# Degree and inverse square root for the normalized Laplacian moved from full matrices to per-partition columns, with a reworked TensorE/VectorE exchange at the start of the kernel

A Trainium2 kernel in raw Bass, reviewed for correctness before it was run.

## The reference

~~~python
import numpy as np
import jax
import jax.numpy as jnp
def _softmax(x, axis=-1):
    return jax.nn.softmax(x, axis=axis)
def _gelu(x):
    return jax.nn.gelu(x, approximate=True)
def _silu(x):
    return jax.nn.silu(x)
def _sigmoid(x):
    return jax.nn.sigmoid(x)
def _layernorm(x, axis=-1, eps=1e-05):
    m = jnp.mean(x, axis=axis, keepdims=True)
    v = jnp.var(x, axis=axis, keepdims=True)
    return (x - m) / jnp.sqrt(v + eps)
def _scatter_add(tgt, idx, src, axis=0):
    return tgt.at[idx].add(src)
def _segment_sum(src, seg, n):
    return jax.ops.segment_sum(src, seg, n)
kernel_name = 'mk_adj_preln_d2_adj_r2_aa3cb6'
def setup_inputs(seed: int=0):
    np.random.seed(seed)
    _w = jnp.asarray
    def _rec_inputs():
        import jax
        import jax.numpy as jnp
        _gk = jax.random.key(seed)
        x = -0.0003929 + 0.9999 * jax.random.normal(jax.random.fold_in(_gk, 1), (128, 128, 128), jnp.float32)
        _w = (1.0 + jnp.arange(128, dtype=jnp.float32)) ** (-0.5)
        _w = _w / _w.mean()
        _pij = jnp.clip(0.125 * _w[:, None] * _w[None, :], 0.0, 1.0)
        _a = jax.random.uniform(jax.random.fold_in(_gk, 2), (128, 128)) < _pij
        _a = jnp.logical_or(_a, jnp.swapaxes(_a, -1, -2))
        _a = jnp.logical_or(_a, jnp.eye(128, dtype=bool))
        _af = _a.astype(jnp.float32)
        _d = jnp.maximum(_af.sum(-1), 1.0) ** (-0.5)
        _af = _af * _d[..., :, None] * _d[..., None, :]
        adj = _af
        return (x, adj)
    x, adj = _rec_inputs()
    def _L0_gnn_setup():
        import jax, jax.numpy as jnp
        import numpy as np
        B, N, D_IN, HID, D_OUT = (64, 512, 128, 128, 128)
        key = jax.random.key(seed)
        kf, ka, kw1, kw2 = jax.random.split(key, 4)
        features = jax.random.normal(kf, (B, N, D_IN), dtype=jnp.float32)
        A = jax.random.uniform(ka, (N, N), dtype=jnp.float32)
        A = 0.5 * (A + A.T)
        lim1 = float(np.sqrt(6.0 / (D_IN + HID)))
        lim2 = float(np.sqrt(6.0 / (HID + D_OUT)))
        W1 = jax.random.uniform(kw1, (D_IN, HID), minval=-lim1, maxval=lim1, dtype=jnp.float32)
        b1 = jnp.zeros((HID,), jnp.float32)
        W2 = jax.random.uniform(kw2, (HID, D_OUT), minval=-lim2, maxval=lim2, dtype=jnp.float32)
        b2 = jnp.zeros((D_OUT,), jnp.float32)
        return {'features': features, 'A': A, 'W1': W1, 'b1': b1, 'W2': W2, 'b2': b2}
    _L0_gnn_all = _L0_gnn_setup()
    _L0_gnn_in = {k: v for k, v in _L0_gnn_all.items() if k in ('W1', 'b1', 'W2', 'b2')}
    del _L0_gnn_all
    def _L1_gnn_setup():
        import jax, jax.numpy as jnp
        import numpy as np
        B, T, D, H = (64, 1024, 128, 128)
        MAX_SKIP = 4
        def _lstm_last(Wih, Whh, bih, bhh, xs):
            N, _, Hd = xs.shape
            bias = bih + bhh
            def step(carry, x_t):
                h, c = carry
                g = x_t @ Wih.T + h @ Whh.T + bias
                i, f, gg, o = jnp.split(g, 4, axis=-1)
                c = jax.nn.sigmoid(f) * c + jax.nn.sigmoid(i) * jnp.tanh(gg)
                h = jax.nn.sigmoid(o) * jnp.tanh(c)
                return ((h, c), None)
            init = (jnp.zeros((N, Hd), xs.dtype), jnp.zeros((N, Hd), xs.dtype))
            (h_last, _), _ = jax.lax.scan(step, init, jnp.swapaxes(xs, 0, 1))
            return h_last
        key = jax.random.key(seed)
        ks = jax.random.split(key, 8)
        s = 0.05
        x = jax.random.normal(ks[0], (B, T, D), jnp.float32)
        adj = jax.random.uniform(ks[1], (T, T), jnp.float32) / T
        Wg0 = jax.random.normal(ks[2], (D, H), jnp.float32) * s
        bg0 = jnp.zeros((H,), jnp.float32)
        Wg1 = jax.random.normal(ks[3], (H, H), jnp.float32) * s
        bg1 = jnp.zeros((H,), jnp.float32)
        Wih = jax.random.normal(ks[4], (MAX_SKIP, 4 * H, H), jnp.float32) * s
        Whh = jax.random.normal(ks[5], (MAX_SKIP, 4 * H, H), jnp.float32) * s
        bih = jax.random.normal(ks[6], (MAX_SKIP, 4 * H), jnp.float32) * s
        bhh = jax.random.normal(ks[7], (MAX_SKIP, 4 * H), jnp.float32) * s
        return dict(x=x, adj=adj, Wg0=Wg0, bg0=bg0, Wg1=Wg1, bg1=bg1, Wih=Wih, Whh=Whh, bih=bih, bhh=bhh)
    _L1_gnn_all = _L1_gnn_setup()
    _L1_gnn_in = {k: v for k, v in _L1_gnn_all.items() if k in ('Wg0', 'bg0', 'Wg1', 'bg1', 'Wih', 'Whh', 'bih', 'bhh')}
    del _L1_gnn_all
    return {'x': x, 'adj': adj, 'L0_gnn_W1': _L0_gnn_in['W1'], 'L0_gnn_b1': _L0_gnn_in['b1'], 'L0_gnn_W2': _L0_gnn_in['W2'], 'L0_gnn_b2': _L0_gnn_in['b2'], 'L1_gnn_Wg0': _L1_gnn_in['Wg0'], 'L1_gnn_bg0': _L1_gnn_in['bg0'], 'L1_gnn_Wg1': _L1_gnn_in['Wg1'], 'L1_gnn_bg1': _L1_gnn_in['bg1'], 'L1_gnn_Wih': _L1_gnn_in['Wih'], 'L1_gnn_Whh': _L1_gnn_in['Whh'], 'L1_gnn_bih': _L1_gnn_in['bih'], 'L1_gnn_bhh': _L1_gnn_in['bhh']}
def reference(x, adj, L0_gnn_W1, L0_gnn_b1, L0_gnn_W2, L0_gnn_b2, L1_gnn_Wg0, L1_gnn_bg0, L1_gnn_Wg1, L1_gnn_bg1, L1_gnn_Wih, L1_gnn_Whh, L1_gnn_bih, L1_gnn_bhh):
    import jax
    import jax.numpy as jnp
    def _L0_gnn_ref(features, A, W1, b1, W2, b2):
        import jax, jax.numpy as jnp
        import numpy as np
        B, N, D_IN, HID, D_OUT = (64, 512, 128, 128, 128)
        deg = jnp.sum(A, axis=0) + jnp.sum(A, axis=1) - jnp.diagonal(A)
        d_inv_sqrt = jnp.where(deg > 0, jax.lax.rsqrt(deg), 0.0)
        L = jnp.diag(deg) - A
        L_norm = d_inv_sqrt[:, None] * L * d_inv_sqrt[None, :]
        _, U = jnp.linalg.eigh(L_norm)
        agg = jnp.einsum('mn,bnd->bmd', U.T, features)
        h = jax.nn.relu(agg @ W1 + b1)
        out = h @ W2 + b2
        return jnp.einsum('nm,bmd->bnd', U, out)
    def _L1_gnn_ref(x, adj, Wg0, bg0, Wg1, bg1, Wih, Whh, bih, bhh):
        import jax, jax.numpy as jnp
        import numpy as np
        B, T, D, H = (64, 1024, 128, 128)
        MAX_SKIP = 4
        def _lstm_last(Wih, Whh, bih, bhh, xs):
            N, _, Hd = xs.shape
            bias = bih + bhh
            def step(carry, x_t):
                h, c = carry
                g = x_t @ Wih.T + h @ Whh.T + bias
                i, f, gg, o = jnp.split(g, 4, axis=-1)
                c = jax.nn.sigmoid(f) * c + jax.nn.sigmoid(i) * jnp.tanh(gg)
                h = jax.nn.sigmoid(o) * jnp.tanh(c)
                return ((h, c), None)
            init = (jnp.zeros((N, Hd), xs.dtype), jnp.zeros((N, Hd), xs.dtype))
            (h_last, _), _ = jax.lax.scan(step, init, jnp.swapaxes(xs, 0, 1))
            return h_last
        h = jax.nn.relu(jnp.einsum('ts,bsh->bth', adj, x @ Wg0 + bg0))
        h = jax.nn.relu(jnp.einsum('ts,bsh->bth', adj, h @ Wg1 + bg1))
        Bv, Tv, Hd = h.shape
        for p in range(1, MAX_SKIP + 1):
            nw = Tv // p
            wins = h[:, :nw * p, :].reshape(Bv * nw, p, Hd)
            last = _lstm_last(Wih[p - 1], Whh[p - 1], bih[p - 1], bhh[p - 1], wins)
            idx = jnp.arange(nw) * p + (p - 1)
            h = h.at[:, idx, :].set(last.reshape(Bv, nw, Hd))
        return h
    h = jnp.maximum(_layernorm(x, axis=-1), 0.0)
    x = x + _L0_gnn_ref(h, adj, L0_gnn_W1, L0_gnn_b1, L0_gnn_W2, L0_gnn_b2)
    h = jnp.maximum(_layernorm(x, axis=-1), 0.0)
    x = x + _L1_gnn_ref(h, adj, L1_gnn_Wg0, L1_gnn_bg0, L1_gnn_Wg1, L1_gnn_bg1, L1_gnn_Wih, L1_gnn_Whh, L1_gnn_bih, L1_gnn_bhh)
    return x
_drawn_inputs = setup_inputs
def setup_inputs(seed=0):
    import zlib
    import numpy as np
    out = dict(_drawn_inputs(seed))
    spreads = {'L0_gnn_b1': (0.0, 0.1),
     'L0_gnn_b2': (0.0, 0.1),
     'L1_gnn_bg0': (0.0, 0.8),
     'L1_gnn_bg1': (0.0, 0.8)}
    factors = {'L1_gnn_Wg0': 8.0,
     'L1_gnn_Wg1': 8.0,
     'L1_gnn_Wih': 8.0,
     'L1_gnn_Whh': 8.0,
     'L1_gnn_bih': 3.175,
     'L1_gnn_bhh': 3.223}
    for name, (base, spread) in spreads.items():
        noise = np.random.default_rng([zlib.crc32(name.encode()), seed]).standard_normal(out[name].shape)
        drawn = base * np.exp(spread * noise) if base else spread * noise
        out[name] = jnp.asarray(drawn.astype(out[name].dtype))
    for name, factor in factors.items():
        out[name] = (out[name] * factor).astype(out[name].dtype)
    return out
~~~

## The kernel before

This version passed the check below.

Parts that the change does not touch are left out, as marked.

~~~python
from contextlib import ExitStack
import concourse.bass as bass
from concourse import mybir
F32 = mybir.dt.float32
ALU = mybir.AluOpType
ACT = mybir.ActivationFunctionType
AX_X = mybir.AxisListType.X
N = 128
F = 16
LEAF = 16
LEVELS = 4
SPLITS = [[64], [32, 96], [16, 48, 80, 112]]
LANES = 2 * LEVELS
QR_SWEEPS = 16
DEFLATE = 8.0 * 2.0 ** -24
QR_EPS2 = (2.0 ** -24) ** 2
TINY = 1e-30
REGULAR = 1e-12
REFINES = 3
HELD = 4
BATCH, D = 128, 128
GB = 4
STREAMS = 4
ROUNDS = BATCH // (GB * STREAMS)
GW = GB * D
SKIPS = 4
LN_EPS = 1e-5
GATE_I, GATE_F, GATE_G, GATE_O = range(4)
HALF = GW // 2
GROUPS = BATCH // GB
RING = 8
FIRST = ROUNDS // 2 * STREAMS * GB
CELLS = [(1, 0, 0, N // 2), (1, 0, N // 2, N // 2)] + [(p, j, 0, N // p) for p in range(2, SKIPS + 1) for j in range(p)]
class Tally:
    def __init__(self, sem, base=0):
        self.sem, self.base, self.n = sem, base, 0
    def did(self, ins):
        ins.then_inc(self.sem, 1)
        self.n += 1
# ... lines 40 to 42 left out
def build(nc, t_in, out):
    with ExitStack() as ctx:
        def sb(name, shape, dt=F32):
            return ctx.enter_context(nc.sbuf_tensor(name, shape, dt))
        def sem(name):
            return ctx.enter_context(nc.semaphore(name))
        banks = [ctx.enter_context(nc.psum_tensor(f"bank{i}", [128, 512], F32)) for i in range(8)]
# ... lines 50 to 57 left out
        A = sb("A", [N, N])
        uB = sb("uB", [N, 2, N])
        UC = sb("UC", [N, N, 3])
# ... lines 61 to 68 left out
        PV = sb("PV", [N, 8 * GW])
        RC = sb("RC", [N, N * LANES])
        BIG = sb("BIG", [N, 8 * GW])
# ... lines 72 to 75 left out
        U = sb("U", [N, N])
        UT = sb("UT", [N, N])
        QT = sb("QT", [N, N])
        cnt = sb("cnt", [N, F])
        XG = sb("XG", [N, F])
        D4 = sb("D4", [N, LEVELS, N])
        EV = sb("EV", [N, LEVELS, N])
# ... lines 83 to 85 left out
        X = sb("X", [N, BATCH, D])
# ... lines 87 to 100 left out
        X_CHUNKS = 4
# ... lines 102 to 123 left out
        PARTS = sum(2 for _, j, _, _ in CELLS if j)
        MIX, LIN, ZED, CONV, CELL = range(5)
        TURN = CELL + len(CELLS)
        ORDER = [(LIN, i) for i in range(STREAMS)]             + [(n, i) for slot in range(ZED, TURN + 1) for pair, n in (((0, 1), slot), ((2, 3), slot - 1))
               for i in pair if n > LIN] + [(TURN + 1, i) for i in range(STREAMS)] + [(TURN, i) for i in (2, 3)]
        NORM_AT = [c for c, (p, j, _, _) in enumerate(CELLS) if p > 2 and j][:GB]
# ... lines 130 to 160 left out
        STEPS = N - 1
        ST, DEN, SGE1, SGE, K3, NHP, PT, R, ACOL = range(10, 19)
        MU = 8
        HUM, HU, HV, HG = range(20, 24)
# ... lines 165 to 174 left out
        LP = slice(0, 1)
# ... lines 176 to 199 left out
        QP = [ahead[:, (6 + c) * N:(7 + c) * N] for c in range(2)]
        QL = [ahead[:, (8 + c) * N:(9 + c) * N] for c in range(2)]
        DOUBLINGS = 6
        INV = 24
        CC, ZZ, LINKED, LF, SIGN, LFA, LFB, PARITY, TEST = 44, 47, 37, 50, 54, 55, 40, 36, 38
        LO, HI, H1, H2, LAM, SCALE = 18, 19, 33, 34, 35, 42
        PAIRS = N // 2
# ... lines 207 to 230 left out
        STAT_LAG = 2
        def stat_at(k):
            return max(0, k - STAT_LAG) + sum(k > 10 * (e + 1) for e in range(BATCH - STEPS + STAT_LAG))
        @block.sync
        def _(sp):
            sp.dma_start(adj[:], t_in["adj"]).then_inc(adj_in, 16)
            for c in range(X_CHUNKS):
                r = slice(c * BATCH // X_CHUNKS, (c + 1) * BATCH // X_CHUNKS)
# ... lines 239 to 260 left out
        def _(pool):
            p = Tally(consts)
            nc.gpsimd.memset(ones[:], 1.0).then_inc(pool_s, 1)
            pool.wait_ge(pool_s, 1)
            p.did(nc.gpsimd.affine_select(out=ident[:, 0:N], in_=ones[:], compare_op=ALU.is_equal, fill=0.0,
                                          base=0, pattern=[[-1, N]], channel_multiplier=1))
            p.did(nc.gpsimd.affine_select(out=below[:, 0:N], in_=ones[:], compare_op=ALU.is_gt, fill=0.0,
                                          base=0, pattern=[[-1, N]], channel_multiplier=1))
            p.did(nc.gpsimd.iota(iota_f[:], pattern=[[1, N]], base=0, channel_multiplier=0,
                                 allow_small_or_imprecise_dtypes=True))
            p.did(nc.gpsimd.iota(iota_p[:], pattern=[[1, 1]], base=0, channel_multiplier=1,
                                 allow_small_or_imprecise_dtypes=True))
            p.did(nc.gpsimd.iota(grid[:], pattern=[[1, F]], base=0, channel_multiplier=F,
                                 allow_small_or_imprecise_dtypes=True))
            p.did(nc.gpsimd.memset(leaf2[:], 1.0))
            p.did(nc.gpsimd.memset(sg, 1.0))
            p.did(nc.gpsimd.memset(half[:], 0.5))
            pool.wait_ge(consts, 8)
            pool.wait_ge(leaf_ready, 1)
            S = lambda i, n=1: sg[:, i:i + n]
            PAR, NEG1, HALF, P_, OG = 0, 2, 4, 14, 18
            q = Tally(pool_q)
            def op(ins):
                q.did(ins)
                q.last(pool)
            op(nc.gpsimd.memset(S(NEG1, 2), -1.0))
# ... lines 287 to 289 left out
            TT = nc.gpsimd.tensor_tensor
            TS = nc.gpsimd.tensor_scalar
            def go(ins):
                return q.did(ins)
            SQ, SE = pick[:, 1, 0:1], pick[:, 2, 0:1]
            go(TS(pick[:, 0, :], d16, 1.0 / LEAF, None, ALU.mult))
# ... lines 296 to 307 left out
            for k in range(QR_SWEEPS):
                go(TT(y16[:, 0:15], d16[:, 0:15], d16[:, 1:16], ALU.mult))
                op(TS(lift[:, 0:15], e16[:, 0:15], 1.0 / QR_EPS2, None, ALU.mult))
                op(TT(y16[:, 0:15], lift[:, 0:15], y16[:, 0:15], ALU.subtract))
                n_live = go(TS(tmp[:, 0:15], y16[:, 0:15], 0.0, None, ALU.is_gt))
                go(TS(runs[0][:, 0:14], y16[:, 1:15], 0.0, None, ALU.is_le))
                pool.wait_ge(pool_q, n_live)
# ... lines 315 to 327 left out
                pool.wait_ge(pool_q, n_p)
                op(TS(S(P_), S(P_), R_, TINY, ALU.add, ALU.add))
                op(TT(S(P_), S(P_), S(HALF), ALU.pow))
                op(TS(S(OG), S(OG), 1.0, S(P_), ALU.subtract, ALU.mult))
# ... lines 332 to 366 left out
                for w, span in ((1, e16), (2, span2), (4, span4), (8, span8)):
                    n_lift = go(TT(lift[:, w:], now[:, 0:LEAF + 1 - w], span[:, w - 1:LEAF], ALU.mult))
                    if w == 1:
                        go(TS(length, fresh, TINY, None, ALU.add))
                        now = length
                        pool.wait_ge(pool_q, n_lift + 1)
# ... lines 373 to 375 left out
                    pool.wait_ge(pool_q, n_len)
                go(TT(shrink[:, 1:LEAF], length[:, 1:LEAF], neg16[:, 1:LEAF], ALU.pow))
                op(TT(ratio[:, 0:LEAF - 1], e16[:, 0:LEAF - 1], length[:, 0:LEAF - 1], ALU.mult))
                n_gam = go(TT(gam, prod, shrink[:, 0:LEAF], ALU.mult))
                n_ratio = go(TT(ratio[:, 0:LEAF - 1], ratio[:, 0:LEAF - 1], shrink[:, 1:LEAF], ALU.mult))
                n_gain = go(TT(gain[:, 0:LEAF - 1], length[:, 2:], shrink[:, 1:LEAF], ALU.mult))
                pool.wait_ge(pool_q, n_gam)
                n_shift = go(TT(d16[:, 0:LEAF - 1], d16[:, 1:LEAF], gam[:, 0:LEAF - 1], ALU.add))
                pool.wait_ge(pool_q, n_gain)
                go(TT(e16[:, 0:LEAF - 1], ratio[:, 0:LEAF - 1], gain[:, 0:LEAF - 1], ALU.mult))
                pool.wait_ge(pool_q, n_shift)
                go(TT(d16[:, 0:LEAF - 1], d16[:, 0:LEAF - 1], gam[:, 1:LEAF], ALU.subtract))
                op(TT(d16[:, LEAF - 1:LEAF], SIG, gam[:, LEAF - 1:LEAF], ALU.add))
            TS(S(PAR), T0, 1.0, S(PAR), ALU.add, ALU.mult).then_inc(leaf_sign, 1)
            def L(i, n=1):
                return sc[:, i:i + n]
            pool.wait_ge(rs_in, 3)
            op(TT(L(ZZ, 3), L(ZZ, 3), L(INV + 1, 3), ALU.mult))
            go(TS(L(LINKED), L(ZZ), L(43), None, ALU.is_gt))
            go(TS(L(CC, 3), L(CC, 3), 0.0, None, ALU.is_lt))
            go(TS(L(LF), V4[:, 0, 0:1], 0.0, None, ALU.is_gt))
            op(TS(L(LF + 1), V4[:, 0, 0:1], 0.0, None, ALU.is_lt))
            op(TS(L(ZZ, 3), L(ZZ, 3), L(43), None, ALU.is_le))
            for l in (2, 1, 0):
                op(TS(L(LF, 2), L(LF, 2), L(CC + l), L(ZZ + l), ALU.subtract, ALU.mult))
                op(TS(L(LF, 2), L(LF, 2), 1.0, L(CC + l), ALU.mult, ALU.add))
            go(TT(L(LFA), L(LF), L(LF + 1), ALU.add))
            nc.gpsimd.tensor_tensor(L(LFB), L(LF), L(LF + 1), ALU.subtract).then_inc(rs_out, 1)
            q.last(pool)
            nc.gpsimd.tensor_scalar(L(LFA), L(LFA), -1.0, None, ALU.add).then_inc(rs_out, 1)
            pool.wait_ge(ln_var, 3)
            nc.gpsimd.tensor_tensor(ln[:, 2, FIRST:BATCH], ln[:, 1, FIRST:BATCH],
                                    half[:].to_broadcast([N, BATCH - FIRST]), ALU.pow).then_inc(last_dev, 1)
        @block.scalar
        def _(act):
            act.wait_ge(rs_in, 1)
            nc.scalar.activation(m[5][:], m[4][:], ACT.Sqrt).then_inc(rs_out, 1)
            def x_statistics(b):
                total, lower, at = ln[:, 0, b:b + 1], ln[:, 3, b:b + 1], X[:, b, :]
                if b % (BATCH // X_CHUNKS) == 0:
                    act.wait_ge(x_in[b // (BATCH // X_CHUNKS)], 16)
                nc.scalar.activation(QP[0], at, ACT.Copy, accum_out=total).then_inc(stats_done, 1)
                act.wait_ge(stats_done, 3 * b + 1)
                nc.scalar.activation(lower, total, ACT.Copy, scale=-1.0 / D).then_inc(stats_done, 1)
                act.wait_ge(stats_done, 3 * b + 2)
                nc.scalar.activation(QP[1], at, ACT.Square, bias=lower,
                                     accum_out=ln[:, 1, b:b + 1]).then_inc(stats_done, 1)
            for k in range(STEPS):
                t = k + 1
                act.wait_ge(s_ready, k + 1)
                nc.scalar.activation(two_sigma(k), banks[7][:, 1:2], ACT.Sqrt, scale=4.0).then_inc(sigma_ready, 1)
                nc.scalar.activation(half_x(k), banks[7][:, 0:1], ACT.Abs, scale=0.5).then_inc(sigma_ready, 1)
                nc.scalar.activation(S_(ST), banks[7][:, 1:2], ACT.Copy, bias=TINY).then_inc(sigma_ready, 1)
                act.wait_ge(a_ready, k + 1)
                nc.scalar.activation(S_(ACOL), A[:, t:t + 1], ACT.Copy, scale=below[:, t:t + 1]).then_inc(acol_ready, 1)
                if t + 1 < N:
                    act.wait_ge(xb_ready, k + 1)
                    nc.scalar.activation(uB[:, k % 2, t + 1:N], banks[0][:, t + 1:N], ACT.Copy).then_inc(row_ready, 1)
                act.wait_ge(sg_ready, k + 1)
                act.wait_ge(sigma_ready, 3 * k + 1)
                nc.scalar.activation(eB[:, k:k + 1], sign(k), ACT.Identity, scale=two_sigma(k)).then_inc(e_ready, 1)
                for b in range(stat_at(k), stat_at(k + 1)):
                    x_statistics(b)
            act.wait_ge(ln_var, 1)
            nc.scalar.activation(ln[:, 2, :], ln[:, 1, :], ACT.Sqrt).then_inc(ln_dev, 1)
            copy = ACT.Copy
            act.wait_ge(q_pe, 1)
            nc.scalar.activation(QA, banks[3][:, 0:N], copy).then_inc(q_act, 1)
            act.wait_ge(q_pe, 2)
            nc.scalar.activation(QI, banks[6][:, 0:N], copy).then_inc(q_act, 1)
            act.wait_ge(q_pe, 3)
            nc.scalar.activation(QU, banks[4][:, 0:N], copy).then_inc(q_act, 1)
            act.wait_ge(q_pe, 4)
# ... lines 449 to 466 left out
            act.wait_ge(ln_done, 1)
            scale = sc[:, SCALE:SCALE + 1]
            nc.scalar.activation(pair_step[:, 1:, 1, 1, 0:LEVELS], EV[:, :, 1:N - 2:2].rearrange("p l b -> p b l"),
                                 ACT.Square, scale=scale).then_inc(ln_dev, 1)
# ... lines 471 to 496 left out
            for g in range(GROUPS + 2):
# ... lines 498 to 501 left out
                if g >= 2:
                    first_keep(g - 2)
            act.wait_ge(rs_in, 2)
            nc.scalar.activation(sc[:, 24:28], sc[:, 20:24], ACT.Sqrt).then_inc(rs_out, 1)
            def batch(it, i, b):
                return it * (STREAMS * GB) + (i * GB + b)
# ... lines 508 to 513 left out
            for it in range(ROUNDS):
# ... lines 515 to 517 left out
                if it == ROUNDS - 2:
                    act.wait_ge(ln_var, 2)
                    nc.scalar.activation(ln[:, 2, 0:FIRST], ln[:, 1, 0:FIRST], ACT.Sqrt).then_inc(ln_dev, 1)
            act.wait_ge(ln_done, 2)
            nc.scalar.activation(act_scratch[:], ln[:, 2, 0:1], ACT.Sigmoid).then_inc(tables, 1)
# ... lines 523 to 525 left out
            def gates(it, c, i, qs):
                p, j, _, nw = CELLS[c]
                T = GB * nw
# ... lines 529 to 536 left out
            def cell_tanh(it, c, i):
                T = GB * CELLS[c][3]
# ... lines 539 to 558 left out
                        if more and c in NORM_AT:
                            normalize(it + 1, i, NORM_AT.index(c), h1_ready)
            half = ROUNDS // 2 - 1
            with nc.scalar.Fori(0, half) as it:
                second_layer(it, True)
            act.wait_ge(ln_done, 3)
            with nc.scalar.Fori(half, ROUNDS - 1) as it:
                second_layer(it, True)
            second_layer(ROUNDS - 1, False)
        B = [b[:, 0:N] for b in banks]
        M = [x[:] for x in m]
        @block.tensor
        def _(pe):
            n = [0]
            def mms(*jobs):
                n[0] += 1
                pe.wait_ge(to_pe, n[0])
                for j in jobs:
                    if len(j) == 2:
                        last = nc.tensor.transpose(j[0], j[1], ident[:, 0:N])
                    else:
                        last = nc.tensor.matmul(j[0], j[1], j[2], start=True, stop=True)
                last.then_inc(from_pe, 1)
            def householder(k):
                pe.wait_ge(x_ready, k + 1)
                t = k + 1
                x_wide = ident[:, N:N + 1].to_broadcast([N, N])
                u_c = UC[:, k, 2:3]
                nc.tensor.matmul(banks[7][:, 0:2], x_wide, ident[:, t:N + 1:N - t], start=True, stop=True).then_inc(s_ready, 1)
                if t + 1 < N:
                    nc.tensor.matmul(banks[0][:, t + 1:N], x_wide, ident[:, t + 1:N], start=True, stop=True).then_inc(xb_ready, 1)
                pe.wait_ge(u_ready, k + 1)
                pe.wait_ge(a_ready, k + 1)
                nc.tensor.matmul(banks[1][:, live(k)], u_c.to_broadcast([N, N]), A[:, live(k)],
                                 start=True, stop=True).then_inc(pb_ready, 1)
                nc.tensor.matmul(banks[2][:, 0:1], A[:], u_c, start=True, stop=True).then_inc(p_ready, 1)
            mms((B[3], ones[:], M[0]))
            mms((B[3], M[6]))
            for k in range(LEAF):
                householder(k)
            mms((B[3], ones[:], M[2]))
            for k in range(LEAF, STEPS):
                householder(k)
            mms((B[3], ones[:], M[2]), (B[4], Um, Um))
            pe.wait_ge(q_in, 1)
            nc.tensor.transpose(B[3], Q1, ident[:, 0:N]).then_inc(q_pe, 1)
            nc.tensor.matmul(B[6], Q1, ident[:, 0:N], start=True, stop=False)
            nc.tensor.matmul(B[6], ident[:, 0:N], ident[:, 0:N], start=False, stop=True).then_inc(q_pe, 1)
            nc.tensor.transpose(B[4], Um, ident[:, 0:N]).then_inc(q_pe, 1)
            nc.tensor.matmul(banks[5][:, 0:1], hB[:], ident[:, 0:1], start=True, stop=True).then_inc(q_pe, 1)
            for e in range(1, DOUBLINGS + 2):
                up, low = (QA, Q1) if e == 1 else (QP[(e - 1) % 2], QL[(e - 1) % 2])
                pe.wait_ge(q_act, powers_kept(e - 1) if e > 1 else 3)
                if e < DOUBLINGS:
                    nc.tensor.matmul(B[3], low, up, start=True, stop=True)
                if e <= DOUBLINGS:
                    nc.tensor.matmul(B[4], up, low, start=True, stop=True).then_inc(q_pe, 1)
                if e > 1:
                    pe.wait_ge(q_act, sum_kept(e - 2))
                    nc.tensor.matmul(B[6], low, QI, start=True, stop=False)
                    nc.tensor.matmul(B[6], ident[:, 0:N], QI, start=False, stop=True).then_inc(q_pe, 1)
            pe.wait_ge(q_act, sum_kept(DOUBLINGS))
            nc.tensor.matmul(B[3], QI, QU, start=True, stop=True).then_inc(q_pe, 1)
            pe.wait_ge(q_act, sum_kept(DOUBLINGS) + 1)
            nc.tensor.matmul(B[4], QU, QV, start=True, stop=False)
            nc.tensor.matmul(B[4], ident[:, 0:N], ident[:, 0:N], start=False, stop=True).then_inc(q_pe, 1)
            pe.wait_ge(weights_in, 16 * (2 * SKIPS + 10))
            for c in range(2 * SKIPS):
                if c >= 2:
                    pe.wait_ge(w_kept, c - 1)
                for q in range(4):
                    last = nc.tensor.transpose(banks[c % 2][:, q * D:(q + 1) * D], w_nat[:, c // SKIPS, c % SKIPS, q, :],
                                               ident[:, 0:N])
                last.then_inc(w_turned, 1)
            pe.wait_ge(w_kept, 2 * SKIPS)
            nc.tensor.transpose(banks[0][:, 0:N], adj[:], ident[:, 0:N])
            K = 4 * SKIPS
            nc.tensor.matmul(banks[0][:, N:N + K], bias_nat[:, 0, :], ident[0:K, 0:K], start=True, stop=False)
# ... lines 637 to 656 left out
            for g in range(GROUPS + 1):
                if g == 7:
                    for c in range(2):
                        pe.wait_ge(stv, c + 1)
                        ins = nc.tensor.matmul(banks[6][:, 0:1], BIG[:, c * N:(c + 1) * N], ones[:, 0:1],
                                               start=(c == 0), stop=(c == 1))
                    ins.then_inc(from_pe, 1)
                if g == GROUPS - HELD:
                    pe.wait_ge(tw, 2 * PAIRS - 1 + 7)
# ... lines 666 to 670 left out
            def also(*jobs):
                for j in jobs:
                    last = nc.tensor.matmul(j[0], j[1], j[2], start=True, stop=True)
                last.then_inc(from_pe, 1)
            def keep_clock(n):
                for _ in range(n):
                    nc.tensor.matmul(banks[0][:, 0:N], ones[:], ones[:], start=True, stop=True)
            mms((banks[6][:, 0:1], sc[:, 30:31].to_broadcast([N, N]), ones[:, 0:1]))
            mms((B[3], V4[:, 0, :]))
            pe.wait_ge(q_act, sum_kept(DOUBLINGS) + 2)
            mms((B[4], QT[:], M[1]))
            also((B[7], M[1], QT[:]), (banks[2][:, 0:1], QT[:], sc[:, 31:32]))
            for r in range(REFINES):
                mms((B[3], Lap[:], U[:]))
                also((B[5], U[:], U[:]))
                mms((B[6], ones[:], V4[:, 1, :]))
                mms((B[4], U[:], M[0]))
                mms((B[1], ones[:], M[2]))
                keep_clock(7 if r < REFINES - 1 else 3)
                if r == REFINES - 1:
                    mms((banks[0][:, 0:3 * N], ones[:], diag3))
                    pe.wait_ge(leaf_sign, 1)
                    also((banks[7][:, 0:1], ones[LP, :], sg[:, 0:1]))
                mms((B[3], UT[:], M[5]))
                also((B[2], M[5], UT[:]))
            mms((B[6], sc[:, 32:33].to_broadcast([N, N]), U[:]))
            also((banks[5][:, 0:1], U[:], sc[:, 32:33]))
            pe.wait_ge(eig_done, 1)
            for it in range(ROUNDS):
# ... lines 700 to 747 left out
            def cell(it, c, i):
                p, j, w0, nw = CELLS[c]
                T = GB * nw
# ... lines 751 to 788 left out
                    elif more:
                        mix(it + 1, i, True)
            for i in range(STREAMS):
                mix(0, i, False)
            with nc.tensor.Fori(0, ROUNDS - 1) as it:
                second_layer(it, True)
            second_layer(ROUNDS - 1, False)
        @block.vector
        def _(dve):
            t = Tally(v_)
            V = nc.vector
            asked, answered = [0], [0]
            def op(ins):
                t.did(ins)
                t.last(dve)
            def ask(ins):
                ins.then_inc(to_pe, 1)
                asked[0] += 1
                answered[0] += 1
                dve.wait_ge(from_pe, answered[0])
            def S(i, n=1):
                return sc[:, i:i + n]
            def total(dst, a, b, alu=ALU.add, junk=None):
                op(V.tensor_tensor_reduce(out=(m[9][:] if junk is None else junk), in0=a, in1=b, scale=1.0, scalar=0.0,
                                          op0=ALU.mult, op1=alu, accum_out=dst))
            I = ident[:, 0:N]
            op(V.memset(sc[:], 0.0))
            op(V.memset(eB[:], 0.0))
            op(V.memset(hB[:], 0.0))
            op(V.memset(UC[:], 0.0))
            op(V.memset(wrow[:], 0.0))
            dve.wait_ge(adj_in, 16)
            dve.wait_ge(consts, 8)
            op(V.tensor_reduce(S(1), adj[:], AX_X, ALU.add))
            total(S(2), adj[:], I)
            op(V.tensor_tensor(S(3), S(1), S(2), ALU.subtract))
            ask(V.scalar_tensor_tensor(out=M[0], in0=I, scalar=S(3), in1=adj[:], op0=ALU.mult, op1=ALU.add))
            op(V.tensor_copy(M[1], B[3]))
            op(V.tensor_scalar(M[3], M[1], 0.0, None, ALU.is_gt))
            V.tensor_scalar(M[4], M[1], TINY, None, ALU.max).then_inc(rs_in, 1)
            dve.wait_ge(rs_in, 1)
            dve.wait_ge(rs_out, 1)
            op(V.reciprocal(M[5], M[5]))
            op(V.tensor_tensor(M[2], M[5], M[5], ALU.mult))
            op(V.tensor_tensor(M[2], M[2], M[4], ALU.mult))
            op(V.tensor_scalar(M[2], M[2], -0.5, 1.5, ALU.mult, ALU.add))
            op(V.tensor_tensor(M[2], M[2], M[5], ALU.mult))
            op(V.tensor_tensor(M[4], M[2], M[3], ALU.mult))
            total(S(7), M[4], I)
            op(V.tensor_tensor(M[5], M[1], I, ALU.mult))
            op(V.tensor_tensor(M[5], M[5], adj[:], ALU.subtract))
            ask(V.scalar_tensor_tensor(out=M[6], in0=M[5], scalar=S(7), in1=M[4], op0=ALU.mult, op1=ALU.mult))
            op(V.tensor_tensor(Lap[:], M[6], B[3], ALU.add))
            op(V.tensor_scalar(Lap[:], Lap[:], 0.5, None, ALU.mult))
            op(V.tensor_tensor(ident[:, N:N + 1], Lap[:, 0:1], below[:, 0:1], ALU.mult))
            V.tensor_copy(A[:], Lap[:]).then_inc(a_ready, 1)
            V.tensor_copy(sc[:, 40:41], sc[:, 1:2]).then_inc(x_ready, 1)
            op(V.tensor_copy(UC[:, 0:N - 1, 0], below[:, 1:N]))
            h = Tally(hv)
            def step(ins):
                h.did(ins)
                return h.n
            def householder(k, before):
                t = k + 1
                nxt = slice(t, t + 1)
                uk = uB[:, k % 2]
                h_k = hB[:, k:k + 1]
                x_c = ident[:, N:N + 1]
                u_c = UC[:, k, 2:3]
                u_t = uk[:, nxt]
                sigma2, sg = two_sigma(k), sign(k)
                x_t = banks[7][:, 0:1]
                dve.wait_ge(sigma_ready, 3 * k + 1)
                dve.wait_ge(hv, before)
                V.scalar_tensor_tensor(out=u_c, in0=S(SGE), scalar=sigma2, in1=x_c,
                                       op0=ALU.mult, op1=ALU.add).then_inc(u_ready, 1)
                dve.wait_ge(sigma_ready, 3 * k + 3)
                V.tensor_scalar(sg, x_t, 0.0, 0.5, ALU.is_ge, ALU.subtract).then_inc(sg_ready, 1)
                n_den = step(V.scalar_tensor_tensor(out=S(DEN), in0=half_x(k), scalar=sigma2, in1=S(ST),
                                                    op0=ALU.mult, op1=ALU.add))
                dve.wait_ge(sg_ready, k + 1)
                n_ut = step(V.scalar_tensor_tensor(out=u_t, in0=sg, scalar=sigma2, in1=x_t, op0=ALU.mult, op1=ALU.add))
                dve.wait_ge(hv, n_den)
                n_h = step(V.reciprocal(h_k, S(DEN)))
                dve.wait_ge(hv, n_ut)
                n_mu = step(V.tensor_scalar(S(MU, 2), UC[:, k, 0:2], u_t, None, ALU.mult))
                dve.wait_ge(hv, n_h)
                dve.wait_ge(u_ready, k + 1)
# ... lines 877 to 902 left out
                following = prepare(k + 1) if k + 1 < STEPS else None
                dve.wait_ge(hv, max(n_a, n_wb))
                V.scalar_tensor_tensor(out=A[:, live(k)], in0=wB[:, live(k)], scalar=S(HU), in1=A[:, live(k)],
                                       op0=ALU.mult, op1=ALU.add).then_inc(a_ready, 1)
# ... lines 907 to 918 left out
            dve.wait_ge(x_ready, LEAF + 1)
            ask(V.tensor_tensor(M[2], A[:], I, ALU.mult))
            op(V.tensor_copy(d16, banks[3][LP, 0:LEAF]))
            op(V.tensor_tensor(e16, eB[LP, 0:LEAF], eB[LP, 0:LEAF], ALU.mult))
            op(V.memset(e16[:, LEAF - 1:LEAF], 0.0))
            op(V.scalar_tensor_tensor(out=S(8), in0=eB[:, LEAF - 1:LEAF], scalar=-1.0, in1=eB[:, LEAF - 1:LEAF],
                                      op0=ALU.mult, op1=ALU.max))
            V.tensor_tensor(d16[:, LEAF - 1:LEAF], d16[:, LEAF - 1:LEAF], sc[LP, 8:9], ALU.subtract).then_inc(leaf_ready, 1)
            for k in range(LEAF, STEPS):
                before = householder(k, before)
            dve.wait_ge(e_ready, STEPS)
            dve.wait_ge(a_ready, N)
            def go(ins):
                return t.did(ins)
            def tell(ins):
                ins.then_inc(to_pe, 1)
                asked[0] += 1
                answered[0] += 1
                return answered[0]
            def also():
                answered[0] += 1
                return answered[0]
            def hear(answer):
                dve.wait_ge(from_pe, answer)
            def told():
                dve.wait_ge(to_pe, asked[0])
            rows = tell(V.tensor_tensor(M[2], A[:], I, ALU.mult))
            op(V.scalar_tensor_tensor(out=QH, in0=hB[:], scalar=-1.0, in1=below[:, 0:N], op0=ALU.mult, op1=ALU.mult))
# ... lines 947 to 958 left out
            def inverse(r):
                mean, var, inv, off = (ln[:, c, r] for c in range(4))
                op(V.reciprocal(inv, inv))
                op(V.tensor_tensor(off, inv, inv, ALU.mult))
                op(V.tensor_tensor(off, off, var, ALU.mult))
# ... lines 964 to 969 left out
            DS, MS = M[5], M[6]
            n_e = go(V.scalar_tensor_tensor(out=M[0], in0=eB[:], scalar=-1.0, in1=eB[:], op0=ALU.mult, op1=ALU.max))
            n_E = go(V.tensor_copy(EV[:], eB[:].unsqueeze(1).to_broadcast([N, LEVELS, N])))
            dve.wait_ge(v_, n_dB)
# ... lines 974 to 981 left out
            dve.wait_ge(v_, n_2)
            go(V.tensor_scalar(M[2], M[2], TINY, -1.0, ALU.max, ALU.mult))
            dve.wait_ge(v_, n_3)
            go(V.tensor_reduce(S(LO), M[3], AX_X, ALU.min))
            dve.wait_ge(v_, n_4)
            n_h = go(V.tensor_reduce(S(HI), M[4], AX_X, ALU.max))
            def pairs(v, l):
                w = N >> l
# ... lines 990 to 997 left out
            dve.wait_ge(v_, n_h)
            n_sc = go(V.tensor_scalar(S(SCALE), S(H1), N * F / (8 * 1.001), 1e-12, ALU.mult, ALU.max))
            for l in range(LEVELS - 1):
                w = N >> (l + 1)
# ... lines 1002 to 1006 left out
                if l == 0:
# ... lines 1008 to 1010 left out
                    dve.wait_ge(v_, n_sc)
                    go(V.reciprocal(S(SCALE), S(SCALE)))
                dve.wait_ge(v_, n_s)
                go(V.tensor_scalar(wrow[:, l, right], wrow[:, l, right], 1.0, None, ALU.add))
# ... lines 1015 to 1018 left out
            off, var, inv, shift = (ln[:, c, :] for c in range(4))
            op(V.reciprocal(inv, inv))
            op(V.tensor_tensor(off, inv, inv, ALU.mult))
            op(V.tensor_tensor(off, off, var, ALU.mult))
# ... lines 1023 to 1030 left out
            UPPER, LOWER = slice(0, PAIRS // 2), slice(PAIRS // 2, PAIRS)
# ... lines 1032 to 1038 left out
            XS = M[8][:, 4 * F:5 * F]
            ends_meet = M[8][:, 5 * F:7 * F].rearrange("p (r f) -> p r f", r=2)
            other = M[8][:, 7 * F:8 * F]
            RESCALED = (10, 21)
            def sturm(sem):
# ... lines 1044 to 1059 left out
                ends = [range(0, PAIRS // 2), range(PAIRS - 1, PAIRS // 2 - 1, -1)]
                told = [s.did(V.tensor_copy(det[:, rows[0], :, :], step_of[:, rows[0], :, 0, :])) for rows in ends]
                for n in range(1, PAIRS // 2):
                    for e, rows in enumerate(ends):
                        dve.wait_ge(sem, told[e])
                        told[e] = s.did(V.tensor_tensor(term[e], step_of[:, rows[n], :, :, :],
                                                        det[:, rows[n - 1], :, :].unsqueeze(1).to_broadcast([N, 2, 2, F]),
                                                        ALU.mult))
# ... lines 1068 to 1093 left out
                go(V.tensor_scalar(even[:, 0:PAIRS:PAIRS - 1, :], det[:, 0:PAIRS:PAIRS - 1, 1, :], 0.0, None, ALU.is_lt))
                dve.wait_ge(v_, n_l)
                go(V.scalar_tensor_tensor(out=ends_meet[:, 0, :], in0=ends_meet[:, 1, :],
                                                scalar=MS[:, N // 2 - 1:N // 2], in1=ends_meet[:, 0, :],
# ... lines 1098 to 1140 left out
            STRETCH = PAIRS // 8
# ... lines 1142 to 1148 left out
            LAMS = 43
            GAM, ONE, DOWN, UP, ZD, ZU = (BIG[:, c * GW:(c + 1) * GW].rearrange("p (l n) -> p l n", l=LEVELS)
                                          for c in range(6))
            TWO = [slice(0, 2), slice(2, 4)]
            LEAST, NORM = 56, 20
            def twisted(sem):
# ... lines 1155 to 1242 left out
                for l in range(LEVELS):
                    dve.wait_ge(v_, max(n_o[l], n_u))
                    n_zd[l] = go(V.tensor_tensor_scan(ZD[:, l, :], DOWN[:, l, :], ONE[:, l, :], 0.0, ALU.mult, ALU.add))
                    n_zu[l] = go(V.tensor_tensor_scan(ZU[:, l, ::-1], UP[:, l, ::-1], ONE[:, l, ::-1], 0.0,
# ... lines 1247 to 1258 left out
            twisted(tw)
            V.tensor_copy(S(41), S(NORM)).then_inc(rs_in, 1)
            n_31 = go(V.scalar_tensor_tensor(out=S(31), in0=ident[:, 64:65], scalar=wrow[:, 0, 64:65], in1=ident[:, 63:64],
                                             op0=ALU.mult, op1=ALU.add))
            largest = tell(V.tensor_tensor(S(30), lam4[:, 0:1], ident[:, N - 1:N], ALU.mult))
            for l in range(LEVELS - 1):
                go(V.scalar_tensor_tensor(out=GAM[:, l, :], in0=V4[:, l + 1, :], scalar=-1.0, in1=V4[:, l + 1, :],
                                          op0=ALU.mult, op1=ALU.max))
            dve.wait_ge(rs_out, 2)
            op(V.reciprocal(S(INV, LEVELS), S(INV, LEVELS)))
            turned = tell(V.tensor_scalar(V4[:, 0, :], V4[:, 0, :], S(INV), None, ALU.mult))
# ... lines 1270 to 1276 left out
            for l in range(LEVELS - 1):
# ... lines 1278 to 1283 left out
                else:
                    ins.then_inc(rs_in, 1)
            hear(first)
            n_mid, n_left, n_row, n_col = 0, 0, 0, 0
            for r in range(REFINES):
# ... lines 1289 to 1311 left out
                if final:
                    dve.wait_ge(rs_out, 4)
                    go(V.tensor_scalar(diag3[:, 2 * N:3 * N], I, S(LINKED), None, ALU.mult))
                    go(V.tensor_scalar(diag3[:, 0:N], I, S(LFA), None, ALU.mult))
# ... lines 1316 to 1319 left out
                n_l = go(V.tensor_tensor(M[6], B[1], M[7], ALU.mult))
                dve.wait_ge(v_, n_l)
                n_s = go(V.tensor_tensor_reduce(out=M[8], in0=M[6], in1=I, scale=1.0, scalar=0.0,
                                                op0=ALU.mult, op1=ALU.add, accum_out=S(52)))
# ... lines 1324 to 1408 left out
            def cell(it, c, i):
                p, j, _, nw = CELLS[c]
                T = GB * nw
# ... lines 1412 to 1420 left out
            def hidden(it, c, i):
                p, j, w0, nw = CELLS[c]
                T = GB * nw
# ... lines 1424 to 1447 left out
            def second_layer(it, more, extra=None):
                waiting = None
                for n, i in ORDER:
# ... lines 1451 to 1458 left out
                    elif n == CONV:
                        dve.wait_ge(conv_ready[i], it + 1)
                        V.tensor_scalar(nodes(HS[i]).rearrange("p n b -> p b n"), batches(bank[i][0]), 0.0, None,
                                        ALU.max).then_inc(H_ready[i], 1)
                    elif CELL <= n < TURN:
                        cell(it, n - CELL, i)
# ... lines 1465 to 1481 left out
_INS = ['x', 'adj', 'L0_gnn_W1', 'L0_gnn_b1', 'L0_gnn_W2', 'L0_gnn_b2', 'L1_gnn_Wg0', 'L1_gnn_bg0', 'L1_gnn_Wg1',
        'L1_gnn_bg1', 'L1_gnn_Wih', 'L1_gnn_Whh', 'L1_gnn_bih', 'L1_gnn_bhh']
_OUTS = [((BATCH, N, D), 'float32')]
def kernel(**inputs):
# ... lines 1486 to 1491 left out
    for name in _INS:
        a = _np.ascontiguousarray(inputs[name])
        arrays[f"in_{name}"] = a
        args[name] = nc.dram_tensor(f"in_{name}", a.shape, _mybir.dt.from_np(a.dtype), kind="ExternalInput").ap()
    o = nc.dram_tensor("out_0", _OUTS[0][0], F32, kind="ExternalOutput").ap()
# ... lines 1497 to 1500 left out
~~~

## The change

The setup of the normalized Laplacian no longer does its degree arithmetic on [128, 128] tiles in which every row repeats the same values. TensorE forms column sums of `adj` as one [128, 1] product as soon as the inputs are in. VectorE adds them to the row sums, and the square root and Newton correction run on single columns of `sc`. A diagonal matrix of the inverse roots is then multiplied by ones to spread it along rows, and one fused instruction scales both sides of `I*deg - adj`. The aim is a shorter serial prologue before the Householder steps.

~~~diff
--- before.py
+++ after.py
@@ -408,9 +408,9 @@
                                     half[:].to_broadcast([N, BATCH - FIRST]), ALU.pow).then_inc(last_dev, 1)
         @block.scalar
         def _(act):
             act.wait_ge(rs_in, 1)
-            nc.scalar.activation(m[5][:], m[4][:], ACT.Sqrt).then_inc(rs_out, 1)
+            nc.scalar.activation(sc[:, 6:7], sc[:, 4:5], ACT.Sqrt).then_inc(rs_out, 1)
             def x_statistics(b):
                 total, lower, at = ln[:, 0, b:b + 1], ln[:, 3, b:b + 1], X[:, b, :]
                 if b % (BATCH // X_CHUNKS) == 0:
                     act.wait_ge(x_in[b // (BATCH // X_CHUNKS)], 16)
@@ -591,9 +591,13 @@
                 pe.wait_ge(a_ready, k + 1)
                 nc.tensor.matmul(banks[1][:, live(k)], u_c.to_broadcast([N, N]), A[:, live(k)],
                                  start=True, stop=True).then_inc(pb_ready, 1)
                 nc.tensor.matmul(banks[2][:, 0:1], A[:], u_c, start=True, stop=True).then_inc(p_ready, 1)
-            mms((B[3], ones[:], M[0]))
+            pe.wait_ge(adj_in, 16)
+            pe.wait_ge(consts, 8)
+            n[0] += 1
+            nc.tensor.matmul(banks[3][:, 0:1], adj[:], ones[:, 0:1], start=True, stop=True).then_inc(from_pe, 1)
+            mms((B[4], ones[:], M[4]))
             mms((B[3], M[6]))
             for k in range(LEAF):
                 householder(k)
             mms((B[3], ones[:], M[2]))
@@ -821,24 +825,24 @@
             dve.wait_ge(consts, 8)
             op(V.tensor_reduce(S(1), adj[:], AX_X, ALU.add))
             total(S(2), adj[:], I)
             op(V.tensor_tensor(S(3), S(1), S(2), ALU.subtract))
-            ask(V.scalar_tensor_tensor(out=M[0], in0=I, scalar=S(3), in1=adj[:], op0=ALU.mult, op1=ALU.add))
-            op(V.tensor_copy(M[1], B[3]))
-            op(V.tensor_scalar(M[3], M[1], 0.0, None, ALU.is_gt))
-            V.tensor_scalar(M[4], M[1], TINY, None, ALU.max).then_inc(rs_in, 1)
+            asked[0] += 1
+            answered[0] += 1
+            dve.wait_ge(from_pe, 1)
+            op(V.tensor_tensor(S(3), S(3), banks[3][:, 0:1], ALU.add))
+            n_l = t.did(V.tensor_scalar(S(5), S(3), 0.0, None, ALU.is_gt))
+            V.tensor_scalar(S(4), S(3), TINY, None, ALU.max).then_inc(rs_in, 1)
+            t.did(V.scalar_tensor_tensor(out=M[5], in0=I, scalar=S(3), in1=adj[:], op0=ALU.mult, op1=ALU.subtract))
             dve.wait_ge(rs_in, 1)
             dve.wait_ge(rs_out, 1)
-            op(V.reciprocal(M[5], M[5]))
-            op(V.tensor_tensor(M[2], M[5], M[5], ALU.mult))
-            op(V.tensor_tensor(M[2], M[2], M[4], ALU.mult))
-            op(V.tensor_scalar(M[2], M[2], -0.5, 1.5, ALU.mult, ALU.add))
-            op(V.tensor_tensor(M[2], M[2], M[5], ALU.mult))
-            op(V.tensor_tensor(M[4], M[2], M[3], ALU.mult))
-            total(S(7), M[4], I)
-            op(V.tensor_tensor(M[5], M[1], I, ALU.mult))
-            op(V.tensor_tensor(M[5], M[5], adj[:], ALU.subtract))
-            ask(V.scalar_tensor_tensor(out=M[6], in0=M[5], scalar=S(7), in1=M[4], op0=ALU.mult, op1=ALU.mult))
+            op(V.reciprocal(S(6), S(6)))
+            op(V.tensor_tensor(S(7), S(6), S(6), ALU.mult))
+            op(V.tensor_tensor(S(7), S(7), S(4), ALU.mult))
+            op(V.tensor_scalar(S(7), S(7), -0.5, 1.5, ALU.mult, ALU.add))
+            op(V.tensor_scalar(S(7), S(7), S(6), S(5), ALU.mult, ALU.mult))
+            ask(V.tensor_scalar(M[4], I, S(7), None, ALU.mult))
+            ask(V.scalar_tensor_tensor(out=M[6], in0=M[5], scalar=S(7), in1=B[4], op0=ALU.mult, op1=ALU.mult))
             op(V.tensor_tensor(Lap[:], M[6], B[3], ALU.add))
             op(V.tensor_scalar(Lap[:], Lap[:], 0.5, None, ALU.mult))
             op(V.tensor_tensor(ident[:, N:N + 1], Lap[:, 0:1], below[:, 0:1], ALU.mult))
             V.tensor_copy(A[:], Lap[:]).then_inc(a_ready, 1)
~~~

## The check

The check is the build for the chip, then a run in the instruction-level simulator with its race detector on. The run must end, and the outputs must be finite and agree with the reference within bounds. The ways it can end:

A. it passes
B. a data race: two accesses to the same memory (SBUF, PSUM or DRAM) that nothing orders, a PSUM bank conflict among them
C. a semaphore race: a wait that different increments can meet, or an increment or clear that is not ordered with a wait and can change what the wait sees
D. deadlock or hang: instructions wait on each other for ever, whether the build finds the cycle, the simulator stops, or the run times out
E. NaN or inf turns up in an output or on the way
F. wrong values: finite, but they differ from the reference by more than the check allows
G. a read of memory that was never written or still holds another tile's data, or an access out of bounds
H. the build refuses the kernel: no space, an operand or instruction that the hardware rules do not allow, or a check of the builder such as low-precision accumulation
I. the chip stops the program with an error

## The review, before the run

**Least trusted: the `to_pe` / `from_pe` handshake.** `mms` raises the Python counter `n[0]`, then emits `pe.wait_ge(to_pe, n[0])`. The counter is only right if VectorE increments the semaphore once per step, which `ask` does with `ins.then_inc(to_pe, 1)`. In the old code the first two `ask`s matched the first two `mms` exactly, with waits for 1 and 2.

In the new code the first product needs no request from VectorE. TensorE runs `n[0] += 1` and issues the matmul with no wait on `to_pe`. VectorE runs `asked[0] += 1` and `answered[0] += 1`. Both sides advance their Python counters, but no instruction increments `to_pe`.

Values in order:
- TensorE: the `adj` × `ones` product ends, `from_pe` = 1, `n[0]` = 1, `to_pe` = 0.
- VectorE: `dve.wait_ge(from_pe, 1)` passes, and the column arithmetic runs.
- VectorE: `ask(V.tensor_scalar(M[4], I, S(7), None, ALU.mult))` makes `to_pe` = 1. `answered[0]` becomes 2, so VectorE waits for `from_pe >= 2`.
- TensorE: `mms((B[4], ones[:], M[4]))` sets `n[0]` = 2 and waits for `to_pe >= 2`.

TensorE needs a second increment, which would come from the next `ask`. VectorE cannot reach that `ask` until TensorE answers. Neither moves again.

An increment in unseen code cannot rescue this. An extra early increment of `to_pe` would have let the old second `mms` read `M[6]` before it was written, and the old version passed. ScalarE stops at `s_ready` and GpSimd at `leaf_ready`, so neither can help.

The prologue should either omit `n[0] += 1` and `asked[0] += 1` while keeping `answered[0] += 1`, or attach a real `to_pe` increment to a VectorE instruction.

**Could anything fail earlier?**
- First matmul inputs: `pe.wait_ge(adj_in, 16)` covers `adj`. `pe.wait_ge(consts, 8)` covers `ones`, since GpSimd waits on `pool_s` before the eight counted constants (two selects, three iotas, three memsets). Safe.
- `banks[3][:, 0:1]`: written by TensorE, read by VectorE after `from_pe >= 1`. The later transpose into `B[3]` waits on `to_pe`. Safe.
- `S(3)`: updated in place by an `op` that waits for its own completion before `S(4)`, `S(5)` and `M[5]` read it. Safe.
- `S(4)` to ScalarE: ordered by `rs_in >= 1`. `sc[:, 6:7]` back to VectorE is ordered by `rs_out >= 1`. The memset of `sc` precedes both through `op`. Safe.
- `S(5)` and `M[5]` are counted with `t.did`. The following `op(V.reciprocal(...))` waits for the whole `v_` count, so both are finished before use. The unused `n_l` is harmless.
- `S(7)` chain: every step is an `op`. The two pointer scalars `S(6)` and `S(5)` are both fp32 [P, 1]. Safe.
- Final scaling: `in0=M[5]` in SBUF and `in1=B[4]` in PSUM. The Trainium skill's PSUM page allows one PSUM tensor input per VectorE instruction. Legal.

**Numerics.** `adj[:]` as stationary operand against a ones column gives column sums on partitions. Adding row sum minus diagonal gives the reference `deg`. `I*deg - adj` is the Laplacian. One Newton step, the `deg > 0` mask, and scaling by `S(7)` and its row broadcast give the normalized matrix. The algebra is right, but the broadcast never happens.

**Downstream.** `told()` waits for `to_pe >= asked[0]`, and later `mms` calls would carry the same deficit of one. The first stop is already at the `M[4]` request.

Chances: A 2%, B 1%, C 1%, D 94%, E 0.5%, F 0.5%, G 0.5%, H 0.5%, I 0%.

Forecast: D.

## The result

The version deadlocked.

~~~text
DeadlockException: Deadlock detected!
simulate(): machine quiescent with 43 timeline(s) still parked — deadlock:
  core 0 I-211: parked on SemWait { wait: SyncWait { sync_type: semaphore, id: 240, ant_name: Some("leaf_ready"), wait_mode: sem_ge_imm, wait_value: Some(1), wait_reg: None }, receive_overhead_ns: 35 }
  core 0 I-213: parked on DeviceAcquire { device: Engine { engine: Pool, component: WAIT_STAGE }, role: OTHER, parts: DeviceParts { mask: 65535, mode: 0 } }
  core 0 I-215: parked on DeviceAcquire { device: Engine { engine: Pool, component: WAIT_STAGE }, role: OTHER, parts: DeviceParts { mask: 65535, mode: 0 } }
  core 0 I-217: parked on DeviceAcquire { device: Engine { engine: Pool, component: WAIT_STAGE }, role: OTHER, parts: DeviceParts { mask: 65535, mode: 0 } }
  core 0 I-219: parked on DeviceAcquire { device: Engine { engine: Pool, component: WAIT_STAGE }, role: OTHER, parts: DeviceParts { mask: 65535, mode: 0 } }
  core 0 I-220: parked on DeviceAcquire { device: Engine { engine: Pool, component: WAIT_STAGE }, role: OTHER, parts: DeviceParts { mask: 65535, mode: 0 } }
  core 0 I-221: parked on DeviceAcquire { device: Engine { engine: Pool, component: WAIT_STAGE }, role: OTHER, parts: DeviceParts { mask: 65535, mode: 0 } }
  core 0 I-223: parked on DeviceAcquire { device: Engine { engine: Pool, component: WAIT_STAGE }, role: OTHER, parts: DeviceParts { mask: 65535, mode: 0 } }
  core 0 I-225: parked on DeviceAcquire { device: Engine { engine: Pool, component: WAIT_STAGE }, role: OTHER, parts: DeviceParts { mask: 65535, mode: 0 } }
  core 0 I-2285: parked on SemWait { wait: SyncWait { sync_type: semaphore, id: 230, ant_name: Some("s_ready"), wait_mode: sem_ge_imm, wait_value: Some(1), wait_reg: None }, receive_overhead_ns: 8 }
  core 0 I-2286: parked on DeviceAcquire { device: Engine { engine: Activation, component: WAIT_STAGE }, role: OTHER, parts: DeviceParts { mask: 65535, mode: 0 } }
  core 0 I-2287: parked on DeviceAcquire { device: Engine { engine: Activation, component: WAIT_STAGE }, role: OTHER, parts: DeviceParts { mask: 65535, mode: 0 } }
  core 0 I-2289: parked on DeviceAcquire { device: Engine { engine: Activation, component: WAIT_STAGE }, role: OTHER, parts: DeviceParts { mask: 65535, mode: 0 } }
  core 0 I-2291: parked on DeviceAcquire { device: Engine { engine: Activation, component: WAIT_STAGE }, role: OTHER, parts: DeviceParts { mask: 65535, mode: 0 } }
  core 0 I-2293: parked on DeviceAcquire { device: Engine { engine: Activation, component: WAIT_STAGE }, role: OTHER, parts: DeviceParts { mask: 65535, mode: 0 } }
[cut]
~~~

## The repair

A later version passed the same check. Against the failing version:

~~~diff
--- before.py
+++ after.py
@@ -588,19 +588,18 @@
                 if t + 1 < N:
                     nc.tensor.matmul(banks[0][:, t + 1:N], x_wide, ident[:, t + 1:N], start=True, stop=True).then_inc(xb_ready, 1)
                 pe.wait_ge(u_ready, k + 1)
                 pe.wait_ge(a_ready, k + 1)
                 nc.tensor.matmul(banks[1][:, live(k)], u_c.to_broadcast([N, N]), A[:, live(k)],
                                  start=True, stop=True).then_inc(pb_ready, 1)
                 nc.tensor.matmul(banks[2][:, 0:1], A[:], u_c, start=True, stop=True).then_inc(p_ready, 1)
             pe.wait_ge(adj_in, 16)
             pe.wait_ge(consts, 8)
-            n[0] += 1
             nc.tensor.matmul(banks[3][:, 0:1], adj[:], ones[:, 0:1], start=True, stop=True).then_inc(from_pe, 1)
             mms((B[4], ones[:], M[4]))
             mms((B[3], M[6]))
             for k in range(LEAF):
                 householder(k)
             mms((B[3], ones[:], M[2]))
             for k in range(LEAF, STEPS):
                 householder(k)
             mms((B[3], ones[:], M[2]), (B[4], Um, Um))
@@ -820,19 +819,18 @@
             op(V.memset(eB[:], 0.0))
             op(V.memset(hB[:], 0.0))
             op(V.memset(UC[:], 0.0))
             op(V.memset(wrow[:], 0.0))
             dve.wait_ge(adj_in, 16)
             dve.wait_ge(consts, 8)
             op(V.tensor_reduce(S(1), adj[:], AX_X, ALU.add))
             total(S(2), adj[:], I)
             op(V.tensor_tensor(S(3), S(1), S(2), ALU.subtract))
-            asked[0] += 1
             answered[0] += 1
             dve.wait_ge(from_pe, 1)
             op(V.tensor_tensor(S(3), S(3), banks[3][:, 0:1], ALU.add))
             n_l = t.did(V.tensor_scalar(S(5), S(3), 0.0, None, ALU.is_gt))
             V.tensor_scalar(S(4), S(3), TINY, None, ALU.max).then_inc(rs_in, 1)
             t.did(V.scalar_tensor_tensor(out=M[5], in0=I, scalar=S(3), in1=adj[:], op0=ALU.mult, op1=ALU.subtract))
             dve.wait_ge(rs_in, 1)
             dve.wait_ge(rs_out, 1)
             op(V.reciprocal(S(6), S(6)))
~~~

## Which parts matter

Each of these was run through the same check:

- only the part of the repair at lines 597 to 597 (from `n[0] += 1`) of the failing version: deadlocked, as before
- only the part of the repair at lines 829 to 829 (from `asked[0] += 1`) of the failing version: deadlocked, as before

## Why

**The fault.** The change removed the VectorE request for the first product but kept counting it. On TensorE, `n[0] += 1` advances the Python counter while the matmul on `adj[:]` is issued with no wait on `to_pe`. On VectorE, `asked[0] += 1` advances the other counter while no instruction increments `to_pe`. From there on, both counters stand one above what `to_pe` can reach.

**Code order.**
- TensorE: the `adj` product with `.then_inc(from_pe, 1)`, then `mms((B[4], ones[:], M[4]))`, then `mms((B[3], M[6]))`, then `householder(0)`. Each `mms` waits on `to_pe` before its matmul and increments `from_pe` after it.
- VectorE: `dve.wait_ge(from_pe, 1)`, the column arithmetic, then `ask(V.tensor_scalar(M[4], ...))`, then `ask(V.scalar_tensor_tensor(out=M[6], ...))`. Each `ask` increments `to_pe` and then waits on `from_pe`.

**The arithmetic.**
1. The first product makes `from_pe` 1, and VectorE passes its first wait.
2. The `M[4]` request makes `to_pe` 1. `answered[0]` is now 2, so VectorE waits for `from_pe >= 2`.
3. On TensorE, `mms` for `M[4]` raises `n[0]` to 2 and waits for `to_pe >= 2`.
4. The second increment of `to_pe` is in the `M[6]` request, behind VectorE's wait. The second increment of `from_pe` is on the `M[4]` product, behind TensorE's wait. Each engine holds what the other needs.

**The message.** ScalarE is parked on `s_ready` for 1, which the first matmul of `householder(0)` would raise. Its program places `act.wait_ge(rs_in, 1)` before that, so VectorE had got as far as writing `S(4)` and raising `rs_in`. GpSimd is parked on `leaf_ready`, raised much later by VectorE. Both are victims. The parked Pool and Activation `WAIT_STAGE` entries are instructions behind them. The message is cut before any `to_pe` or `from_pe` wait, so that pair is derived from the code.

**The repair.** It has two deletions, and both are needed.
- Deleting `n[0] += 1` lets the `M[4]` step wait for 1 and the `M[6]` step for 2, which are the values the two `ask` calls produce. This opens the cycle above.
- Deleting `asked[0] += 1` makes VectorE's count equal to the increments it really issues. The function seen to read it is `told()`, with `dve.wait_ge(to_pe, asked[0])`. A count one too high makes such a wait ask for an increment that has not been issued.

The part runs decide this. With only `asked[0] += 1` removed, TensorE still waits for 2, and the run deadlocked as expected. With only `n[0] += 1` removed, the prologue should get through, yet that run deadlocked too. A later `told()` is the likely place, but its call sites are among the left-out lines and that run's message is not printed.

`answered[0] += 1` rightly stays, because the first product does increment `from_pe`. The column arithmetic, the square root on `sc` and the new use of `banks[4]` have nothing to do with the fault: the repair leaves them as they are, and the repaired version passed. The repair cures the fault, because each counter again equals the number of real increments.

Keeping both counters and attaching a real `to_pe` increment to a VectorE instruction before the first product's answer is awaited should also balance them (not run).

## On a chip

The fault would hang a chip as well: TensorE and VectorE would each wait for a semaphore value that only the other, already stopped, could supply. This rests on the code's counts and on the Trainium skill's page "Debugging Trainium Hangs", which lists unsatisfiable semaphore waits among the causes of kernel hangs; no chip run is shown.

## The review in hindsight

The review was right in both letter and cause. The deciding step was to write the semaphore values beside the Python counters after the first product: "`from_pe` = 1, `n[0]` = 1, `to_pe` = 0". The wait for 2 against a single available increment followed at once.

It also closed the possibility that unseen code raised `to_pe`, by arguing from the old version's pass. It placed ScalarE at `s_ready` and GpSimd at `leaf_ready`, as the message shows.

Its proposed correction, to omit both counter lines and keep `answered[0] += 1`, is the repair that passed. Its remark that `told()` waits for `to_pe >= asked[0]` gives the likely reason why removing `n[0] += 1` alone was not enough. No real flaw stands out.

## What to carry to other kernels

When a step in a two-way semaphore exchange stops needing a request, check the request count and the answer count separately: each rise of a builder-side counter should match one emitted increment of the semaphore it stands for, on whichever engine that increment is issued. Write the real semaphore value beside each counter for the first few steps after the change. Look for every counter that mirrors the same semaphore on either engine, because here correcting one of the two still deadlocked. In a deadlock message, the engines named first may only be victims, so use the waits they have already passed to narrow down where the others stopped.
